# A change to a kernel

A Trainium2 kernel in raw Bass. Each change is traced through the code before it is run; then its result is given, and at the end why.

## The inputs

From the reference program:

~~~python
kernel_name = 'mk_flamingo_gated_d1_seqx_r8_8cf8cb'
~~~

The reference program's inputs, by name, type and shape:

~~~text
x: float32 [32, 64, 512]
ctx_1024: float32 [32, 64, 128]
g_xattn: float32 [1]
g_ffn: float32 [1]
L0_xattn_Wq: float32 [64, 64]
L0_xattn_Wk: float32 [64, 64]
L0_xattn_Wv: float32 [64, 64]
L0_xattn_Wskip: float32 [64, 64]
L0_ffn_kernel: bool [512, 512]
L0_ffn_scale: float32 []
~~~

## The kernel

This version passes the check below.

~~~python
from contextlib import ExitStack
import concourse.bass as bass
from concourse import mybir
F32 = mybir.dt.float32
F16 = mybir.dt.float16
U8 = mybir.dt.uint8
ALU = mybir.AluOpType
ACT = mybir.ActivationFunctionType
AX_X = mybir.AxisListType.X
P = 128
EPS = 1e-5
def live(count):
    return not isinstance(count, int) or count > 0
def flamingo_gated_block(nc, x, ctx, g_xattn, g_ffn, Wq, Wk, Wv, Wskip, signs, scale, out):
    B, C, N = x.shape
    M = ctx.shape[2]
    PAIRS = B * C // P
    NT = N // P
    assert 2 * C == P and M == P and N == 4 * P and PAIRS % 2 == 0 and PAIRS >= 8
    x_pairs = x.rearrange("(t b) c n -> (b c) t n", b=2)
    ctx_pairs = ctx.rearrange("(t b) c m -> (b c) t m", b=2)
    out_pairs = out.rearrange("(t b) c n -> (b c) t n", b=2)
    halves = [slice(0, C), slice(C, 2 * C)]
    with ExitStack() as stack:
        def sbuf(name, shape, dtype=F32):
            return stack.enter_context(nc.sbuf_tensor(name, shape, dtype))
        def bank(name, shape):
            return stack.enter_context(nc.psum_tensor(name, shape, F32))
        def sem(name):
            return stack.enter_context(nc.semaphore(name))
        ident = sbuf("ident", [P, P])
        minus_half = sbuf("minus_half", [P, 2])
        wq_sb = sbuf("wq_sb", [C, C])
        wk_sb = sbuf("wk_sb", [C, C])
        wskip_twice = sbuf("wskip_twice", [C, 2, C])
        wv_twice = sbuf("wv_twice", [C, 2, C])
        gates = sbuf("gates", [P, 4])
        tanh_gates = sbuf("tanh_gates", [P, 2])
        ffn_gain = sbuf("ffn_gain", [P, 1])
        signs_raw = sbuf("signs_raw", [P, NT, N], U8)
        signs_sb = sbuf("signs_sb", [P, NT, N], F16)
        score_w = sbuf("score_w", [P, P])
        skip_w = sbuf("skip_w", [P, P])
        value_w = sbuf("value_w", [P, P])
        x_all = sbuf("x_all", [P, PAIRS, N])
        ctx_in = sbuf("ctx_in", [P, 2, M])
        keys_values = sbuf("keys_values", [P, 2, 2, P])
        up = sbuf("up", [P, 2, N])
        x1 = sbuf("x1", [P, 2, N])
        minus_max = sbuf("minus_max", [P, 2, NT])
        sums = sbuf("sums", [P, 2, NT])
        inv_sums = sbuf("inv_sums", [P, 2, NT])
        probs = sbuf("probs", [P, 2, 2, NT, M])
        probs_t = sbuf("probs_t", [P, 2, 2, N])
        moments = sbuf("moments", [P, 2, 6])
        mean_var = sbuf("mean_var", [P, 2, 2])
        var_eps = sbuf("var_eps", [P, 2])
        minus_mean = sbuf("minus_mean", [P, 2])
        rstd = sbuf("rstd", [P, 2])
        shift = sbuf("shift", [P, 2])
        x1_normed = sbuf("x1_normed", [P, NT, P])
        turned_hi = sbuf("turned_hi", [P, NT, P], F16)
        turned_lo = sbuf("turned_lo", [P, NT, P], F16)
        ps_scores = [bank(f"ps_scores{b}", [P, NT, M]) for b in range(2)]
        ps_probs_t = [bank(f"ps_probs_t{b}", [P, N]) for b in range(2)]
        ps_attn = bank("ps_attn", [P, N])
        ps_turned = bank("ps_turned", [P, NT, P])
        ps_ffn = bank("ps_ffn", [P, N])
        ps_kv = bank("ps_kv", [P, 4, P])
        w_loaded = sem("w_loaded")
        gates_loaded = sem("gates_loaded")
        signs_loaded = sem("signs_loaded")
        x_loaded = [sem(f"x_loaded{k}") for k in range(2)]
        ctx_loaded = [sem(f"ctx_loaded{k}") for k in range(2)]
        stored = sem("stored")
        consts_set = sem("consts_set")
        ident_ready = sem("ident_ready")
        tanh_ready = sem("tanh_ready")
        gain_ready = sem("gain_ready")
        w_products = sem("w_products")
        w_ready = sem("w_ready")
        signs_ready = sem("signs_ready")
        kv_made = sem("kv_made")
        attn_made = sem("attn_made")
        ffn_made = sem("ffn_made")
        x1_turned = sem("x1_turned")
        kv_ready = sem("kv_ready")
        up_ready = sem("up_ready")
        hi_ready = sem("hi_ready")
        probs_t0_ready = sem("probs_t0_ready")
        probs_t1_ready = sem("probs_t1_ready")
        lo_ready = sem("lo_ready")
        x_measured = sem("x_measured")
        x1_ready = sem("x1_ready")
        x1_measured = sem("x1_measured")
        out_ready = sem("out_ready")
        x1_normed_ready = sem("x1_normed_ready")
        scores_made = sem("scores_made")
        max_ready = sem("max_ready")
        exp_ready = sem("exp_ready")
        inv_ready = sem("inv_ready")
        probs_ready = sem("probs_ready")
        probs_turned = sem("probs_turned")
        aggregated = sem("aggregated")
        stats_ready = sem("stats_ready")
        rstd_made = sem("rstd_made")
        norm_ready = sem("norm_ready")
        moments_seen = sem("moments_seen")
        norm_seen = sem("norm_seen")
        block = stack.enter_context(nc.Block())
        def norms_in(t):
            if isinstance(t, int):
                return slice(0 if t + 2 < PAIRS else 1, 2 if t >= 1 else 1)
            return slice(0, 2)
        @block.sync
        def _(sp):
            def load(t, par):
                if live(t - 1):
                    sp.wait_ge(x_measured, t - 1)
                sp.dma_start(x_all[:, t, :], x_pairs[:, t, :]).then_inc(x_loaded[par], 16)
                if live(t - 1):
                    sp.wait_ge(kv_made, t - 1)
                sp.dma_start(ctx_in[:, par, :], ctx_pairs[:, t, :]).then_inc(ctx_loaded[par], 16)
            def store(t):
                sp.wait_ge(out_ready, t + 1)
                sp.dma_start(out_pairs[:, t, :], x_all[:, t, :]).then_inc(stored, 16)
            load(0, 0)
            sp.dma_start(wk_sb[:, :], Wk).then_inc(w_loaded, 16)
            sp.dma_start(wq_sb[:, :], Wq).then_inc(w_loaded, 16)
            load(1, 1)
            for b in range(2):
                sp.dma_start(wv_twice[:, b, :], Wv).then_inc(w_loaded, 16)
                sp.dma_start(wskip_twice[:, b, :], Wskip).then_inc(w_loaded, 16)
            sp.dma_start(signs_raw[:, :, :], signs.rearrange("(k p) f -> p k f", p=P)).then_inc(signs_loaded, 16)
            LAG = 7
            for t in range(2, LAG):
                load(t, t % 2)
            with sp.Fori(LAG, PAIRS - 2, 2) as t:
                for odd in range(2):
                    load(t + odd, (LAG + odd) % 2)
                    store(t + odd - LAG)
            for t in range(PAIRS - 1, PAIRS):
                load(t, t % 2)
            for t in range(PAIRS - 1 - LAG, PAIRS):
                store(t)
            sp.wait_ge(stored, 16 * PAIRS)
        @block.tensor
        def _(pe):
            def kv(t, par):
                pe.wait_ge(ctx_loaded[par], 16 * (t // 2 + 1) if isinstance(t, int) else (t - par) * 8 + 16)
                if live(t):
                    pe.wait_ge(kv_ready, t)
                pe.matmul(ps_kv[:, 0, :], score_w[:, :], ctx_in[:, par, :], start=True, stop=True)
                pe.matmul(ps_kv[:, 1, :], ctx_in[:, par, :], value_w[:, :], start=True, stop=True).then_inc(kv_made, 1)
            def scores(t, b, par):
                if b == 0:
                    pe.wait_ge(up_ready, t + 1)
                    pe.wait_ge(kv_ready, t + 1)
                if live(2 * t + b - 1):
                    pe.wait_ge(exp_ready, 2 * t + b - 1)
                half = halves[b]
                for j in range(NT):
                    mm = pe.matmul(ps_scores[b][:, j, :], up[half, par, j * P:(j + 1) * P],
                                   keys_values[half, par, 0, :], start=True, stop=True)
                mm.then_inc(scores_made, 1)
            def values(t, par):
                pe.wait_ge(probs_t0_ready, t + 1)
                pe.wait_ge(probs_t1_ready, t + 1)
                for b, half in enumerate(halves):
                    mm = pe.matmul(ps_attn[half, :], keys_values[:, par, 1, half], probs_t[:, par, b, :],
                                   start=False, stop=True, skip_group_check=True)
                mm.then_inc(attn_made, 1)
            def ffn(t):
                pe.wait_ge(hi_ready, t + 1)
                pe.wait_ge(lo_ready, t + 1)
                if live(t):
                    pe.wait_ge(out_ready, t)
                for part in (turned_hi, turned_lo):
                    for k in range(NT):
                        mm = pe.matmul(ps_ffn[:, :], part[:, k, :], signs_sb[:, k, :],
                                       start=part is turned_hi and k == 0, stop=part is turned_lo and k == NT - 1)
                mm.then_inc(ffn_made, 1)
            def skip(t, par):
                if live(t):
                    pe.wait_ge(x1_ready, t)
                pe.matmul(ps_attn[:, :], skip_w[:, :], up[:, par, :], start=True, stop=False, skip_group_check=True)
            def turn_probs(t, b, par):
                pe.wait_ge(probs_ready, 2 * t + b + 1)
                for j in range(NT):
                    mm = pe.transpose(ps_probs_t[b][:, j * P:(j + 1) * P], probs[:, par, b, j, :], ident[:, :])
                mm.then_inc(probs_turned, 1)
            def turn_x1(t):
                pe.wait_ge(x1_normed_ready, t + 1)
                for k in range(NT):
                    mm = pe.transpose(ps_turned[:, k, :], x1_normed[:, k, :], ident[:, :])
                mm.then_inc(x1_turned, 1)
            def step(t, par, peeled=True):
                now = not peeled or 0 <= t < PAIRS
                before = not peeled or 1 <= t <= PAIRS
                if now:
                    scores(t, 0, par)
                if before:
                    turn_probs(t - 1, 1, 1 - par)
                if now:
                    scores(t, 1, par)
                if not peeled or t >= 3:
                    ffn(t - 3)
                if before:
                    values(t - 1, 1 - par)
                if not peeled or 2 <= t <= PAIRS + 1:
                    turn_x1(t - 2)
                if not peeled or t + 1 < PAIRS:
                    kv(t + 1, 1 - par)
                if now:
                    turn_probs(t, 0, par)
                    skip(t, par)
            pe.wait_ge(w_loaded, 16 * 6)
            for b, half in enumerate(halves):
                pe.matmul(ps_scores[0][half, 0, half], wk_sb[:, :], wq_sb[:, :], start=True, stop=True)
            pe.wait_ge(ident_ready, 2)
            pe.transpose(ps_scores[0][:, 1, 0:C], wskip_twice[:, :, :].rearrange("o b c -> o (b c)"), ident[0:C, 0:C])
            pe.transpose(ps_scores[0][:, 2, 0:C], wv_twice[:, :, :].rearrange("o b c -> o (b c)"),
                         ident[0:C, 0:C]).then_inc(w_products, 1)
            pe.wait_ge(w_ready, 1)
            kv(0, 0)
            for t in range(0, 3):
                step(t, t % 2)
            pe.wait_ge(signs_ready, 1)
            for t in range(3, 5):
                step(t, t % 2)
            with pe.Fori(5, PAIRS - 2, 2) as t:
                for odd in range(2):
                    step(t + odd, (1 + odd) % 2, peeled=False)
            for t in range(PAIRS - 1, PAIRS + 3):
                step(t, t % 2)
        @block.scalar
        def _(act):
            def head(t):
                act.wait_ge(x1_turned, t + 1)
                if live(t):
                    act.wait_ge(ffn_made, t)
                nc.scalar.activation(turned_hi[:, :, :], ps_turned[:, :, :], ACT.Copy).then_inc(hi_ready, 1)
            def exponentials(t, b, par):
                act.wait_ge(max_ready, 2 * t + b + 1)
                for j in range(NT):
                    last = nc.scalar.activation(probs[:, par, b, j, :], ps_scores[b][:, j, :], ACT.Exp,
                                                bias=minus_max[:, b, j:j + 1], accum_out=sums[:, b, j:j + 1])
                last.then_inc(exp_ready, 1)
            def copy_kv(t, par):
                act.wait_ge(kv_made, t + 1)
                if live(t - 1):
                    act.wait_ge(attn_made, t - 1)
                nc.scalar.activation(keys_values[:, par, :, :], ps_kv[:, 0:2, :], ACT.Copy).then_inc(kv_ready, 1)
            def normalize(t, par):
                act.wait_ge(norm_ready, t + 1)
                nc.scalar.activation(up[:, par, :], x_all[:, t, :], ACT.Identity, bias=shift[:, 0:1],
                                     scale=rstd[:, 0:1]).then_inc(up_ready, 1)
            def copy_probs(t, par):
                act.wait_ge(probs_turned, 2 * t + 1)
                if live(t - 1):
                    act.wait_ge(attn_made, t - 1)
                nc.scalar.activation(probs_t[:, par, 0, :], ps_probs_t[0][:, :], ACT.Copy).then_inc(probs_t0_ready, 1)
            def step(t, par, peeled=True):
                now = not peeled or 0 <= t < PAIRS
                if now:
                    exponentials(t, 0, par)
                    exponentials(t, 1, par)
                if not peeled or t + 1 < PAIRS:
                    normalize(t + 1, 1 - par)
                    copy_kv(t + 1, 1 - par)
                if not peeled or 2 <= t <= PAIRS + 1:
                    head(t - 2)
                if now:
                    copy_probs(t, par)
            act.dma_start(gates[:, 0:1], g_xattn[None, :].broadcast_to([P, 1])).then_inc(gates_loaded, 16)
            act.dma_start(gates[:, 1:2], g_ffn[None, :].broadcast_to([P, 1])).then_inc(gates_loaded, 16)
            act.dma_start(gates[:, 2:3], scale[None, :].broadcast_to([P, 1])).then_inc(gates_loaded, 16)
            act.wait_ge(gates_loaded, 48)
            nc.scalar.activation(tanh_gates[:, :], gates[:, 0:2], ACT.Tanh).then_inc(tanh_ready, 1)
            for t in range(-1, 3):
                step(t, t % 2)
            with act.Fori(3, PAIRS - 2, 2) as t:
                for odd in range(2):
                    step(t + odd, (1 + odd) % 2, peeled=False)
            for t in range(PAIRS - 1, PAIRS + 2):
                step(t, t % 2)
        @block.vector
        def _(dve):
            def rest(t):
                dve.wait_ge(hi_ready, t + 1)
                nc.vector.tensor_tensor(turned_lo[:, :, :], ps_turned[:, :, :], turned_hi[:, :, :],
                                        ALU.subtract).then_inc(lo_ready, 1)
            def maxima(t, b):
                dve.wait_ge(scores_made, 2 * t + b + 1)
                nc.vector.tensor_reduce(minus_max[:, b, :], ps_scores[b][:, :, :], AX_X, ALU.max,
                                        negate=True).then_inc(max_ready, 1)
            def measure_x(t, par):
                dve.wait_ge(x_loaded[par], 16 * (t // 2 + 1) if isinstance(t, int) else (t - par) * 8 + 16)
                nc.vector.bn_stats(moments[:, 0, :], x_all[:, t, :]).then_inc(x_measured, 1)
            def residual(t, par):
                if live(t - 1):
                    dve.wait_ge(out_ready, t - 1)
                dve.wait_ge(attn_made, t + 1)
                nc.vector.tensor_tensor(x1[:, par, :], ps_attn[:, :], x_all[:, t, :], ALU.add).then_inc(x1_ready, 1)
            def measure_x1(t, par):
                dve.wait_ge(x1_ready, t + 1)
                nc.vector.bn_stats(moments[:, 1, :], x1[:, par, :]).then_inc(x1_measured, 1)
            def statistics(t):
                cols = norms_in(t)
                if cols.start == 0:
                    dve.wait_ge(x_measured, t + 3)
                if cols.stop == 2:
                    dve.wait_ge(x1_measured, t)
                if live(t + 2):
                    dve.wait_ge(norm_ready, t + 2)
                dve.sem_inc(moments_seen, 1)
                if cols.start == 0:
                    last = nc.vector.bn_aggr(mean_var[:, 0, :], moments[:, 0, :])
                if cols.stop == 2:
                    last = nc.vector.bn_aggr(mean_var[:, 1, :], moments[:, 1, :])
                last.then_inc(aggregated, 1)
                dve.wait_ge(aggregated, t + 3)
                nc.vector.tensor_scalar(minus_mean[:, cols], mean_var[:, cols, 0], -1.0, None, ALU.mult)
                nc.vector.tensor_scalar(var_eps[:, cols], mean_var[:, cols, 1], EPS, None,
                                        ALU.add).then_inc(stats_ready, 1)
            def invert(t, b):
                if live(2 * t + b - 1):
                    dve.wait_ge(probs_ready, 2 * t + b - 1)
                dve.wait_ge(exp_ready, 2 * t + b + 1)
                nc.vector.reciprocal(inv_sums[:, b, :], sums[:, b, :]).then_inc(inv_ready, 1)
            def result(t, par):
                dve.wait_ge(ffn_made, t + 1)
                nc.vector.scalar_tensor_tensor(out=x_all[:, t, :], in0=ps_ffn[:, :], scalar=ffn_gain[:, 0:1],
                                               in1=x1[:, par, :], op0=ALU.mult, op1=ALU.add).then_inc(out_ready, 1)
            def copy_probs(t, par):
                dve.wait_ge(probs_turned, 2 * t + 2)
                if live(t - 1):
                    dve.wait_ge(attn_made, t - 1)
                nc.vector.tensor_copy(probs_t[:, par, 1, :], ps_probs_t[1][:, :]).then_inc(probs_t1_ready, 1)
            def step(t, par, peeled=True):
                now = not peeled or 0 <= t < PAIRS
                before = not peeled or 1 <= t <= PAIRS
                if now:
                    maxima(t, 0)
                if before:
                    copy_probs(t - 1, 1 - par)
                if now:
                    maxima(t, 1)
                    invert(t, 0)
                if not peeled or t + 2 < PAIRS:
                    measure_x(t + 2, par)
                if not peeled or t >= 3:
                    result(t - 3, 1 - par)
                if before:
                    residual(t - 1, 1 - par)
                if now:
                    invert(t, 1)
                if before:
                    measure_x1(t - 1, 1 - par)
                if not peeled or 2 <= t <= PAIRS + 1:
                    rest(t - 2)
                if not peeled or t <= PAIRS:
                    statistics(t)
            nc.vector.memset(minus_half[:, :], -0.5).then_inc(consts_set, 1)
            for w in (score_w, skip_w, value_w):
                nc.vector.memset(w[:, :], 0.0).then_inc(consts_set, 1)
            step(-2, 0)
            dve.wait_ge(tanh_ready, 1)
            nc.vector.tensor_tensor(ffn_gain[:, :], tanh_gates[:, 1:2], gates[:, 2:3], ALU.mult).then_inc(gain_ready, 1)
            dve.wait_ge(w_products, 1)
            dve.wait_ge(consts_set, 4)
            for half in halves:
                nc.vector.tensor_scalar(score_w[half, half], ps_scores[0][half, 0, half], float(C) ** -0.5, None,
                                        ALU.mult)
                nc.vector.tensor_scalar(skip_w[half, half], ps_scores[0][half, 1, 0:C], tanh_gates[half, 0:1], None,
                                        ALU.mult)
                last = nc.vector.tensor_scalar(value_w[half, half], ps_scores[0][half, 2, 0:C],
                                               tanh_gates[half, 0:1], None, ALU.mult)
            last.then_inc(w_ready, 1)
            dve.wait_ge(gain_ready, 1)
            for t in range(-1, 3):
                step(t, t % 2)
            with dve.Fori(3, PAIRS - 4, 2) as t:
                for odd in range(2):
                    step(t + odd, (1 + odd) % 2, peeled=False)
            for t in range(PAIRS - 3, PAIRS + 3):
                step(t, t % 2)
        @block.gpsimd
        def _(pool):
            def norm_factors(t):
                cols = norms_in(t)
                pool.wait_ge(stats_ready, t + 3)
                if live(t + 2) and (not isinstance(t, int) or t + 1 < PAIRS):
                    pool.wait_ge(up_ready, t + 2)
                nc.gpsimd.tensor_tensor(rstd[:, cols], var_eps[:, cols], minus_half[:, cols],
                                        ALU.pow).then_inc(rstd_made, 1)
                pool.wait_ge(rstd_made, t + 3)
                nc.gpsimd.tensor_tensor(shift[:, cols], minus_mean[:, cols], rstd[:, cols],
                                        ALU.mult).then_inc(norm_ready, 1)
            def normalize_x1(t, par):
                pool.wait_ge(norm_ready, t + 4)
                if live(t):
                    pool.wait_ge(x1_turned, t)
                pool.sem_inc(norm_seen, 1)
                nc.gpsimd.tensor_scalar(x1_normed[:, :, :].rearrange("p k n -> p (k n)"), x1[:, par, :],
                                        rstd[:, 1:2], shift[:, 1:2], ALU.mult, ALU.add).then_inc(x1_normed_ready, 1)
            def divide(t, b, par):
                pool.wait_ge(inv_ready, 2 * t + b + 1)
                nc.gpsimd.tensor_tensor(probs[:, par, b, :, :], probs[:, par, b, :, :],
                                        inv_sums[:, b, :, None].broadcast_to([P, NT, M]),
                                        ALU.mult).then_inc(probs_ready, 1)
            def step(t, par, peeled=True):
                if not peeled or 0 <= t < PAIRS:
                    divide(t, 0, par)
                    divide(t, 1, par)
                if not peeled or t <= PAIRS:
                    norm_factors(t)
                if not peeled or 1 <= t <= PAIRS:
                    normalize_x1(t - 1, 1 - par)
            nc.gpsimd.memset(ident[:, :], 0.0).then_inc(ident_ready, 1)
            pool.wait_ge(ident_ready, 1)
            nc.gpsimd.affine_select(out=ident[:, :], in_=ident[:, :], compare_op=ALU.not_equal, fill=1.0, base=0,
                                    pattern=[[-1, P]], channel_multiplier=1).then_inc(ident_ready, 1)
            pool.wait_ge(consts_set, 1)
            step(-2, 0)
            pool.wait_ge(signs_loaded, 16)
            for k in range(NT):
                last = nc.gpsimd.tensor_scalar(signs_sb[:, k, :], signs_raw[:, k, :], 2.0, -1.0, ALU.mult, ALU.add)
            last.then_inc(signs_ready, 1)
            for t in range(-1, 3):
                step(t, t % 2)
            with pool.Fori(3, PAIRS - 4, 2) as t:
                for odd in range(2):
                    step(t + odd, (1 + odd) % 2, peeled=False)
            for t in range(PAIRS - 3, PAIRS + 2):
                step(t, t % 2)
_INS = ["x", "ctx_1024", "g_xattn", "g_ffn", "L0_xattn_Wq", "L0_xattn_Wk", "L0_xattn_Wv", "L0_xattn_Wskip",
        "L0_ffn_kernel", "L0_ffn_scale"]
def kernel(**inputs):
    import numpy as np
    import concourse.bacc as bacc
    from concourse.bass_utils import run_bass_kernel_spmd as run
    nc = bacc.Bacc("TRN2", target_bir_lowering=False, num_devices=1)
    arrays, args = {}, []
    for name in _INS:
        a = np.ascontiguousarray(inputs[name])
        arrays[f"in_{name}"] = a
        args.append(nc.dram_tensor(f"in_{name}", a.shape, mybir.dt.from_np(a.dtype), kind="ExternalInput").ap())
    shape = inputs["x"].shape
    args.append(nc.dram_tensor("out", shape, F32, kind="ExternalOutput").ap())
    flamingo_gated_block(nc, *args)
    return run(nc, [arrays], core_ids=[0]).results[0]["out"]
~~~

## The check

Each version is built for the chip and then run in the instruction-level simulator with its race detector on. The run must end, and the outputs must be finite and agree with the reference within bounds. A version can fail by a data race, a semaphore race, a deadlock, NaN or inf, wrong values, a read of memory that it has not written, or a refusal by the build. The simulator fills memory that was never written with NaN and refuses most reads of bytes that still belong to an earlier tile.

## Change 1, to the kernel above

~~~diff
--- before.py
+++ after.py
@@ -16,6 +16,7 @@
     M = ctx.shape[2]
     PAIRS = B * C // P
     NT = N // P
+    WARM_UP = 16
     assert 2 * C == P and M == P and N == 4 * P and PAIRS % 2 == 0 and PAIRS >= 8
     x_pairs = x.rearrange("(t b) c n -> (b c) t n", b=2)
     ctx_pairs = ctx.rearrange("(t b) c m -> (b c) t m", b=2)
@@ -67,6 +68,7 @@
         ps_turned = bank("ps_turned", [P, NT, P])
         ps_ffn = bank("ps_ffn", [P, N])
         ps_kv = bank("ps_kv", [P, 4, P])
+        setup_banks = [b[:, 0, :] for b in (ps_scores[0], ps_scores[1], ps_turned)]
         w_loaded = sem("w_loaded")
         gates_loaded = sem("gates_loaded")
         signs_loaded = sem("signs_loaded")
@@ -114,23 +116,29 @@
             return slice(0, 2)
         @block.sync
         def _(sp):
-            def load(t, par):
+            def load_x(t, par):
                 if live(t - 1):
                     sp.wait_ge(x_measured, t - 1)
                 sp.dma_start(x_all[:, t, :], x_pairs[:, t, :]).then_inc(x_loaded[par], 16)
+            def load_ctx(t, par):
                 if live(t - 1):
                     sp.wait_ge(kv_made, t - 1)
                 sp.dma_start(ctx_in[:, par, :], ctx_pairs[:, t, :]).then_inc(ctx_loaded[par], 16)
+            def load(t, par):
+                load_x(t, par)
+                load_ctx(t, par)
             def store(t):
                 sp.wait_ge(out_ready, t + 1)
                 sp.dma_start(out_pairs[:, t, :], x_all[:, t, :]).then_inc(stored, 16)
-            load(0, 0)
+            load_x(0, 0)
             sp.dma_start(wk_sb[:, :], Wk).then_inc(w_loaded, 16)
             sp.dma_start(wq_sb[:, :], Wq).then_inc(w_loaded, 16)
-            load(1, 1)
-            for b in range(2):
-                sp.dma_start(wv_twice[:, b, :], Wv).then_inc(w_loaded, 16)
-                sp.dma_start(wskip_twice[:, b, :], Wskip).then_inc(w_loaded, 16)
+            load_ctx(0, 0)
+            twice = [C, 2, C]
+            sp.dma_start(wv_twice[:, :, :], Wv[:, None, :].broadcast_to(twice)).then_inc(w_loaded, 16)
+            load_x(1, 1)
+            sp.dma_start(wskip_twice[:, :, :], Wskip[:, None, :].broadcast_to(twice)).then_inc(w_loaded, 16)
+            load_ctx(1, 1)
             sp.dma_start(signs_raw[:, :, :], signs.rearrange("(k p) f -> p k f", p=P)).then_inc(signs_loaded, 16)
             LAG = 7
             for t in range(2, LAG):
@@ -214,15 +222,19 @@
                 if now:
                     turn_probs(t, 0, par)
                     skip(t, par)
-            pe.wait_ge(w_loaded, 16 * 6)
+            pe.wait_ge(ident_ready, 2)
+            for _ in range(WARM_UP):
+                pe.matmul(ps_ffn[:, 0:P], ident[:, :], ident[:, :], start=True, stop=True)
+            pe.wait_ge(w_loaded, 16 * 4)
             for b, half in enumerate(halves):
-                pe.matmul(ps_scores[0][half, 0, half], wk_sb[:, :], wq_sb[:, :], start=True, stop=True)
-            pe.wait_ge(ident_ready, 2)
-            pe.transpose(ps_scores[0][:, 1, 0:C], wskip_twice[:, :, :].rearrange("o b c -> o (b c)"), ident[0:C, 0:C])
-            pe.transpose(ps_scores[0][:, 2, 0:C], wv_twice[:, :, :].rearrange("o b c -> o (b c)"),
-                         ident[0:C, 0:C]).then_inc(w_products, 1)
-            pe.wait_ge(w_ready, 1)
+                mm = pe.matmul(setup_banks[0][half, half], wk_sb[:, :], wq_sb[:, :], start=True, stop=True)
+            mm.then_inc(w_products, 1)
+            for k, w in ((1, wv_twice), (2, wskip_twice)):
+                pe.transpose(setup_banks[k][:, 0:C], w[:, :, :].rearrange("o b c -> o (b c)"),
+                             ident[0:C, 0:C]).then_inc(w_products, 1)
+            pe.wait_ge(w_ready, 2)
             kv(0, 0)
+            pe.wait_ge(w_ready, 3)
             for t in range(0, 3):
                 step(t, t % 2)
             pe.wait_ge(signs_ready, 1)
@@ -272,9 +284,6 @@
                     head(t - 2)
                 if now:
                     copy_probs(t, par)
-            act.dma_start(gates[:, 0:1], g_xattn[None, :].broadcast_to([P, 1])).then_inc(gates_loaded, 16)
-            act.dma_start(gates[:, 1:2], g_ffn[None, :].broadcast_to([P, 1])).then_inc(gates_loaded, 16)
-            act.dma_start(gates[:, 2:3], scale[None, :].broadcast_to([P, 1])).then_inc(gates_loaded, 16)
             act.wait_ge(gates_loaded, 48)
             nc.scalar.activation(tanh_gates[:, :], gates[:, 0:2], ACT.Tanh).then_inc(tanh_ready, 1)
             for t in range(-1, 3):
@@ -367,16 +376,13 @@
             step(-2, 0)
             dve.wait_ge(tanh_ready, 1)
             nc.vector.tensor_tensor(ffn_gain[:, :], tanh_gates[:, 1:2], gates[:, 2:3], ALU.mult).then_inc(gain_ready, 1)
-            dve.wait_ge(w_products, 1)
             dve.wait_ge(consts_set, 4)
-            for half in halves:
-                nc.vector.tensor_scalar(score_w[half, half], ps_scores[0][half, 0, half], float(C) ** -0.5, None,
-                                        ALU.mult)
-                nc.vector.tensor_scalar(skip_w[half, half], ps_scores[0][half, 1, 0:C], tanh_gates[half, 0:1], None,
-                                        ALU.mult)
-                last = nc.vector.tensor_scalar(value_w[half, half], ps_scores[0][half, 2, 0:C],
-                                               tanh_gates[half, 0:1], None, ALU.mult)
-            last.then_inc(w_ready, 1)
+            for w, k, factor in ((score_w, 0, None), (value_w, 1, tanh_gates), (skip_w, 2, tanh_gates)):
+                dve.wait_ge(w_products, k + 1)
+                for half in halves:
+                    last = nc.vector.tensor_scalar(w[half, half], setup_banks[k][half, half if k == 0 else slice(0, C)],
+                                                   factor[half, 0:1] if k else float(C) ** -0.5, None, ALU.mult)
+                last.then_inc(w_ready, 1)
             dve.wait_ge(gain_ready, 1)
             for t in range(-1, 3):
                 step(t, t % 2)
@@ -417,6 +423,8 @@
                     norm_factors(t)
                 if not peeled or 1 <= t <= PAIRS:
                     normalize_x1(t - 1, 1 - par)
+            for k, scalar in enumerate((g_xattn, g_ffn, scale)):
+                pool.dma_start(gates[:, k:k + 1], scalar[None, :].broadcast_to([P, 1])).then_inc(gates_loaded, 16)
             nc.gpsimd.memset(ident[:, :], 0.0).then_inc(ident_ready, 1)
             pool.wait_ge(ident_ready, 1)
             nc.gpsimd.affine_select(out=ident[:, :], in_=ident[:, :], compare_op=ALU.not_equal, fill=1.0, base=0,
~~~

### Trace

1. Hunks in order.
 a. A constant `WARM_UP = 16`.
 b. `setup_banks`: views `b[:, 0, :]` of `ps_scores[0]`, `ps_scores[1]`, `ps_turned`, each [128, 128].
 c. SP: `load` is split into `load_x` and `load_ctx`. The start-up loads are reordered; `wv_twice` and `wskip_twice` are each filled by one broadcast DMA (`w_loaded`).
 d. PE: the `ident_ready` wait moves first, 16 matmuls go into `ps_ffn[:, 0:P]`, `w_loaded` is awaited at 64, the setup products go to three banks with three `w_products` increments, and `w_ready` is awaited at 2 and then 3.
 e. ACT: three gate DMAs leave.
 f. DVE: the weight scaling is regrouped by weight, with a `w_products` wait and a `w_ready` increment for each.
 g. Pool: the gate DMAs arrive at the head of its stream (`gates`, `gates_loaded`).

2. Views. `bank` gives [128, 4, 128] fp32, which is 2048 bytes, so each name fills one bank: two scores, two probs_t, attn, turned, ffn and kv make 8. `setup_banks[0][half, half]` is the same place as the old `ps_scores[0][half, 0, half]`. `setup_banks[1]` and `[2]` lie in two other banks. The comprehension's `b` stays local. Slicing a view again is what `x_pairs[:, t, :]` does to a rearranged one. No space is added.

3. `w_loaded`. Are there as many increments as PE expects? `wk_sb`, `wq_sb`, `wv_twice` and `wskip_twice` give 4 × 16 = 64, and PE waits for `16 * 4`. Only the full sum passes, so mixed partial completions of the four cannot satisfy it early. The Trainium skill on DMA warns about intermediate values of a shared semaphore; 64 here is the total of all that will ever arrive.

4. Broadcast DMA. `Wv[:, None, :].broadcast_to([C, 2, C])` reads Wv row o at step 0 for b = 0 and 1, and the destination `wv_twice[o, b, c]` gets Wv[o, c] twice, the same contents as the old loop. Destination elements are each named once; the skill's DMA rules allow a repeated source. Dim 0 is the 64 partitions on the SBUF side and the last dim is contiguous. All bytes of both tiles are written.

5. SP order. Could the split change a guard? For t = 0 and t = 1, `live(t - 1)` sees -1 and 0, so there is no wait in either half. For t = 2, `load` calls `load_x` (x_measured ≥ 1) and then `load_ctx` (kv_made ≥ 1), exactly the former sequence, and the signs DMA is still issued before it. In the Fori and at PAIRS - 1 nothing differs. `x_loaded[0]` receives loads 0, 2, 4 as before, with load 2 behind the measurement of load 0.

6. Gates on Pool. Who writes `gates` before ACT reads it? Pool issues k = 0, 1, 2 with `g_xattn`, `g_ffn`, `scale` into columns 0, 1, 2, the old mapping, 16 each. ACT keeps `act.wait_ge(gates_loaded, 48)`, the full total. DVE reads `gates[:, 2:3]` after `tanh_ready`, which ACT raises after that wait. These are plain copies with no cast or transpose, legal on a Pool-issued queue. Pool itself waits for nothing before issuing them.

7. Warm-up. Operands: `ident` is [128, 128] fp32, output [128, 128] in `ps_ffn`, 512 bytes per partition within its bank. Is `ident` complete? Pool's memset raises `ident_ready` to 1, Pool waits for 1, affine_select raises it to 2, and PE waits for 2. Does anyone else touch `ps_ffn` meanwhile? Only DVE's `result(t)` reads it, after `ffn_made` ≥ 1, and `ffn(0)` is later on PE. The tensor-engine page states that MATMULs start and complete in program order, so warm-up writes precede `ffn(0)`. `ffn(0)` opens with start=True over all 512 columns, so neither data nor written-bits of the warm-up survive. The repeated writes to one place are from one engine, in order.

8. Products. PE: two matmuls with wk and wq into bank 0, increment on the second (w_products = 1); transpose of `wv_twice` into `ps_scores[1]` (2); transpose of `wskip_twice` into `ps_turned` (3). In-order completion makes the increment on the second matmul cover the first; their quadrants differ (0–63, 64–127), so the second's flag clear spares the first. DVE's tuples are (score_w, 0), (value_w, 1), (skip_w, 2), waiting 1, 2, 3: value takes Wv's bank and skip takes Wskip's. Names agree.

9. Does splitting the wait produce a bank conflict? While DVE reads bank `ps_scores[0]` after w_products = 1, PE may write `ps_scores[1]` or `ps_turned`. While DVE reads `ps_scores[1]` after 2, PE may write `ps_turned`. After the third product PE stops at `w_ready` 2. When it is 2, DVE may still be reading `ps_turned` for skip_w, and PE runs `kv(0, 0)`, writing `ps_kv` only. All pairs are separate banks. ACT may then start `copy_kv(0, 0)` on `ps_kv`, but only after kv_made 1. ACT reads `ps_scores` and `ps_turned` only behind later semaphores.

10. Reads of the weights. `kv(0, 0)` reads all of `score_w` and `value_w`: diagonal blocks at w_ready 1 and 2, zeros from the memsets behind DVE's `consts_set` 4 wait that precedes every increment. `skip_w` is first read in `skip(0, 0)` in step(0), after `pe.wait_ge(w_ready, 3)`. That same wait guards `scores(0, 0)`, `scores(0, 1)` and `turn_x1(0)`, which rewrite the three setup banks. Each increment sits on the second half's instruction; DVE runs in strict order and the old code relied on one increment after six such writes, so the coverage is not weaker.

11. DVE scalars. For k = 0 the factor is not indexed (`if k else float(C) ** -0.5`), so `None` is harmless. For k = 1 and 2, `tanh_gates[half, 0:1]` starts on the same partitions as the input, and `tanh_ready` is awaited earlier. Shapes: out [64, 64]; the input is bank 0 `[half, half]`, or columns 0:64 on partitions `half`. The transpose of [64, 128] gives [128, 64], so both halves hold the transposed weight. Each instruction has one PSUM input.

12. Cycles. DVE `step(-2, 0)` needs x 0 only. Pool `step(-2, 0)` needs stats_ready and consts_set. ACT needs the gates, then raises tanh_ready; its step(-1) needs norm_ready 1 from Pool and kv_made 1. PE needs ident, weights, then w_ready 2 from DVE, which needs tanh_ready and w_products 1 and 2, already raised. Then w_ready 3 follows without PE's help. SP's kv_made ≥ 1 is met after `kv(0, 0)`. Pool's `signs_loaded` wait precedes its step(-1), and the signs are issued unconditionally. No loop closes.

13. Weighing. Every count matches (64, 48, 2, 1/2/3, 2 then 3). The riskiest new access is `kv(0, 0)` running while DVE still scales skip_w out of `ps_turned`; it is closed by `kv` touching only `ps_kv` and by `pe.wait_ge(w_ready, 3)` before step(0). What remains is builder acceptance of the re-sliced views and the middle-axis broadcast, both akin to existing forms. The forecast is that it passes.

Verdict before the run: it passes the check (chance of passing: 91 in 100).

### Result

The version passed the check.

## Why change 1 passed

A near version failed with a data race:

~~~text
PsumBankConflict: PSUM bank conflict (core 0): DVE READ(ps_scores0) and the earlier PE WRITE(ps_scores0) both use PSUM bank 0, partitions 0-31, and nothing orders them: the earlier instruction is PE instruction #20 and engine DVE is only synchronized with PE instructions through #18.
Prior Instruction I-202 :  PE Matmult out=[dt.float32@ps_scores0_set+256:[[512, 128], [1, 64]]] in=[dt.float32@ident_set:[[128, 64], [1, 64]], dt.float32@wskip_twice_set:[[128, 64], [1, 128]]] start_tensor_calc=True stop_tensor_calc=True is_transpose=True tile_size=(64, 128) tile_position=(0, 0)  update:S[w_products]++1
[cut]
~~~

From that version to this one:

~~~diff
--- before.py
+++ after.py
@@ -69,4 +69,5 @@
         ps_ffn = bank("ps_ffn", [P, N])
         ps_kv = bank("ps_kv", [P, 4, P])
+        setup_banks = [b[:, 0, :] for b in (ps_scores[0], ps_scores[1], ps_turned)]
         w_loaded = sem("w_loaded")
         gates_loaded = sem("gates_loaded")
@@ -227,8 +228,8 @@
             pe.wait_ge(w_loaded, 16 * 4)
             for b, half in enumerate(halves):
-                mm = pe.matmul(ps_scores[0][half, 0, half], wk_sb[:, :], wq_sb[:, :], start=True, stop=True)
+                mm = pe.matmul(setup_banks[0][half, half], wk_sb[:, :], wq_sb[:, :], start=True, stop=True)
             mm.then_inc(w_products, 1)
             for k, w in ((1, wv_twice), (2, wskip_twice)):
-                pe.transpose(ps_scores[0][:, k, 0:C], w[:, :, :].rearrange("o b c -> o (b c)"),
+                pe.transpose(setup_banks[k][:, 0:C], w[:, :, :].rearrange("o b c -> o (b c)"),
                              ident[0:C, 0:C]).then_inc(w_products, 1)
             pe.wait_ge(w_ready, 2)
@@ -380,5 +381,5 @@
                 dve.wait_ge(w_products, k + 1)
                 for half in halves:
-                    last = nc.vector.tensor_scalar(w[half, half], ps_scores[0][half, k, half if k == 0 else slice(0, C)],
+                    last = nc.vector.tensor_scalar(w[half, half], setup_banks[k][half, half if k == 0 else slice(0, C)],
                                                    factor[half, 0:1] if k else float(C) ** -0.5, None, ALU.mult)
                 last.then_inc(w_ready, 1)
~~~

The change lets DVE scale the first product while PE is still writing the later ones: DVE waits `dve.wait_ge(w_products, k + 1)` per weight instead of for all products at once. That is safe only if the products lie in different PSUM banks. The line that keeps it right is `setup_banks = [b[:, 0, :] for b in (ps_scores[0], ps_scores[1], ps_turned)]`: each tensor is [128, 4, 128] fp32, 2048 bytes per partition, one bank.

The near version put all three at `ps_scores[0][:, k, ...]`. Its message names DVE's READ of `ps_scores0` and PE's transpose of `wskip_twice_set` at `ps_scores0_set+256`, which is k = 2, on bank 0, partitions 0-31. DVE was synchronized with PE only through #18 while the transpose is #20; by the printed order #18 is likely the second weight matmul and the reader the `score_w` scaling. Different columns did not help: the rule, in the message and on the PSUM page, is per bank and 32-partition quadrant.

In the kernel before the change one bank was enough, because the only `w_products` increment sat on the last transpose and DVE waited for it. Reuse of the three banks is held by `pe.wait_ge(w_ready, 3)` before `step(0)`.

The trace in hindsight. The forecast was right. Step 9 decided it: it pairs each DVE read with the PE writes still possible and finds separate banks, including `kv(0, 0)` on `ps_kv`. Step 10 adds the wait at 3 before the banks are rewritten. The counts hold: `w_loaded` 4 × 16 = 64, `gates_loaded` 3 × 16 = 48, `w_products` 3, `w_ready` 3. Step 13 left builder acceptance of the re-sliced views and of the middle-axis broadcast open; the pass settles both for the build and simulator. The chip was not run.

To carry over. When one wait for several PSUM products is split so that an engine reads the first while PE writes the next, check that the products lie in separate banks (or quadrants), not merely in separate columns.
